# A change to a kernel

A Trainium2 kernel in raw Bass. Each change is traced through the code before it is run; then its result is given, and at the end why.

## The inputs

From the reference program:

~~~python
kernel_name = 'mk_xattn_seq_d2_seqx_r4_5fe2f9'
~~~

The reference program's inputs, by name, type and shape:

~~~text
x: float32 [32, 256, 256]
ctx_1024: float32 [32, 120, 256]
L0_xattn_Wq: float32 [256, 256]
L0_xattn_bq: float32 [256]
L0_xattn_Wk: float32 [256, 256]
L0_xattn_bk: float32 [256]
L0_xattn_Wv: float32 [256, 256]
L0_xattn_bv: float32 [256]
L0_xattn_Wo: float32 [256, 256]
L0_xattn_bo: float32 [256]
L0_xattn_W1: float32 [256, 1024]
L0_xattn_b1: float32 [1024]
L0_xattn_W2: float32 [1024, 256]
L0_xattn_b2: float32 [256]
L0_xattn_ln_q_g: float32 [256]
L0_xattn_ln_q_b: float32 [256]
L0_xattn_ln_ff_g: float32 [256]
L0_xattn_ln_ff_b: float32 [256]
L1_xattn_gamma: float32 [256]
L1_xattn_beta: float32 [256]
~~~

## The kernel

This version passes the check below. Parts that the changes do not touch are left out, as marked.

~~~python
from collections import namedtuple
from contextlib import ExitStack
import concourse.bass as bass
from concourse import mybir
F32 = mybir.dt.float32
F32R = mybir.dt.float32r
ALU = mybir.AluOpType
ACT = mybir.ActivationFunctionType
AX = mybir.AxisListType
Batch = namedtuple("Batch", "half slot")
def number(b):
    return 2 * b.half + b.slot
def done(b, per=1, k=None):
    return per * number(b) + (per if k is None else k)
def wait(eng, sem, count):
    if not isinstance(count, int) or count > 0:
        eng.wait_ge(sem, count)
def build(nc, x, ctx, Wq, bq, Wk, bk, Wv, bv, Wo, bo, W1, b1, W2, b2,
          ln_q_g, ln_q_b, ln_ff_g, ln_ff_b, gamma, beta, out):
    P = 128
    B, LQ, D = x.shape
    LK = ctx.shape[1]
    FF = W1.shape[1]
    H = 16
    DH = D // H
    QT = LQ // P
    KD = D // P
    PAIRS = H // 2
    NU = FF // (2 * P)
    BANK = 512
    VW = 32
    KVW = D + 2
    PARTS = 3
    LN_EPS = 1e-5
    Z_EPS = 1e-6
    SCALE = float(DH) ** -0.5
    assert QT == 2 and KD == 2 and B % 2 == 0 and B >= 10 and QT * D == BANK and SCALE == 0.25
    es = ExitStack()
    with es:
        def sb(name, shape, dt=F32):
            return es.enter_context(nc.sbuf_tensor(name, shape, dt))
        def sem(name):
            return es.enter_context(nc.semaphore(name))
        wq_hi, wq_lo = sb("wq_hi", [P, KD, D], F32R), sb("wq_lo", [P, KD, D], F32R)
        wk_hi, wk_lo = sb("wk_hi", [P, KD, D], F32R), sb("wk_lo", [P, KD, D], F32R)
        wv_hi, wv_lo = sb("wv_hi", [P, KD, D], F32R), sb("wv_lo", [P, KD, D], F32R)
        wo_hi, wo_lo = sb("wo_hi", [P, KD, D], F32R), sb("wo_lo", [P, KD, D], F32R)
        w1_hi, w1_lo = sb("w1_hi", [P, KD, FF], F32R), sb("w1_lo", [P, KD, FF], F32R)
        w2_hi, w2_lo = sb("w2_hi", [P, FF // P, D], F32R), sb("w2_lo", [P, FF // P, D], F32R)
        cols = sb("cols", [P, 7, KD])
        bq_sum, bq_col, q_gain = sb("bq_sum", [P, KD]), sb("bq_col", [P, KD]), sb("q_gain", [P, KD])
        b1_raw, b1_col, b1_half = (sb(n, [P, FF // P]) for n in ("b1_raw", "b1_col", "b1_half"))
# ... lines 53 to 97 left out
        mean_rstd, mean_shift = sb("mean_rstd", [P, QT]), sb("mean_shift", [P, QT])
        wq_raw = hn
        rows = probs[0:1].rearrange("o h q -> o (h q)")[:, 0:4 * D]
        w1_in = act_f[:].rearrange("p u (i n) -> p (u i n)", i=2).rearrange("p (k n) -> p k n", k=KD)
        w2_in = x2_tiles[:].rearrange("p i t e -> p (i t e)").rearrange("p (c n) -> p c n", n=D)
        wqkvo_in = x3_tiles[:].rearrange("p i t e -> p (i t e)").rearrange("p (i k n) -> p i k n", i=4, k=KD)
        S = es.enter_context(nc.psum_tensor("S", [P, 4, BANK], F32))
        X = es.enter_context(nc.psum_tensor("X", [P, 4, BANK], F32))
        wq_loaded, wkv_loaded, small_loaded, w2_loaded, dense_small_loaded = (
            sem(n) for n in ("wq_loaded", "wkv_loaded", "small_loaded", "w2_loaded", "dense_small_loaded"))
        gain_loaded, wo_w1_loaded = sem("gain_loaded"), sem("wo_w1_loaded")
        passed, ones_set, wq_ordered, fixed_set, ident_set = (
            sem(n) for n in ("passed", "ones_set", "wq_ordered", "fixed_set", "ident_set"))
        k_fixed = sem("k_fixed")
        bq_ps, b1_ps, rows_ps, w_hid, dense_hid, gain_set, bq_set, proj_set = (
            sem(n) for n in ("bq_ps", "b1_ps", "rows_ps", "w_hid", "dense_hid", "gain_set", "bq_set", "proj_set"))
        bv_spread, b1_set, dense_set = (sem(n) for n in ("bv_spread", "b1_set", "dense_set"))
        x_loaded = [sem(f"x_loaded{i}") for i in range(2)]
# ... lines 116 to 138 left out
        SMALL_COUNT, DENSE_SMALL_COUNT, FIXED_COUNT = 16 * 5, 16 * 8, 4
        block = es.enter_context(nc.Block())
        def periods(eng, period, set_up_projections=None):
            def line(n):
                return [Batch(m // 2, m % 2) if 0 <= m < B else None for m in (n + 1, n, n - 1, n - 2, n - 3, n - 4)]
            for n in range(-1, 6):
                period(eng, *line(n))
                if n == -1 and set_up_projections is not None:
                    set_up_projections()
            with eng.Fori(0, B // 2 - 4) as j:
                period(eng, Batch(j + 3, 1), Batch(j + 3, 0), Batch(j + 2, 1), Batch(j + 2, 0), Batch(j + 1, 1), Batch(j + 1, 0))
                period(eng, Batch(j + 4, 0), Batch(j + 3, 1), Batch(j + 3, 0), Batch(j + 2, 1), Batch(j + 2, 0), Batch(j + 1, 1))
            for n in range(B - 2, B + 4):
                period(eng, *line(n))
        raw, permuted = "p (g j r) -> p g r j", "p (g r j) -> p g r j"
        def chunks(w, order):
            return [w[:, k].rearrange(order, g=KD, r=2 * DH) for k in range(KD)]
        def settled(eng):
            eng.sem_inc(passed)
        def is_first(b):
            return isinstance(b.half, int) and b == Batch(0, 0)
        @block.sync
        def _(sp):
            def load_x(b):
                wait(sp, x_bo_set, number(b) - 1)
                sp.dma_start(xs[:, b.slot], x[bass.ds(number(b), 1)].rearrange("b (t p) d -> p (b t) d", p=P)
                             ).then_inc(x_loaded[b.slot], 16)
            def load_c(b):
                for sem_ in (cT_ps, k_phi_set, c_split):
                    wait(sp, sem_, number(b) - 1)
                sp.dma_start(cs[:, b.slot], ctx[bass.ds(number(b), 1)].rearrange("b k d -> k (b d)")
                             ).then_inc(c_loaded[b.slot], 16)
            def load_weight(dst, w, sem_):
                sp.dma_start(dst, w.rearrange("(k p) n -> p k n", p=P)).then_inc(sem_, 16)
            def load_columns(i, v, sem_):
                sp.dma_start(cols[:, i], v.rearrange("(k p) -> p k", p=P), allow_slow_non_contiguous=True).then_inc(sem_, 16)
            load_weight(wqkvo_in[:, 0], Wq, wq_loaded)
            load_x(Batch(0, 0))
            load_c(Batch(0, 0))
            load_columns(3, ln_q_g, gain_loaded)
            load_columns(4, ln_q_b, small_loaded)
            load_weight(wqkvo_in[:, 1], Wk, wkv_loaded)
            load_weight(wqkvo_in[:, 2], Wv, wkv_loaded)
            for i, v in enumerate((bq, bk)):
                for g in range(KD):
                    sp.dma_start(cols[:, i, g:g + 1], v[g * P:(g + 1) * P].rearrange("(j r o) -> r j o", r=2 * DH, o=1),
                                 allow_slow_non_contiguous=True).then_inc(small_loaded, 16)
            load_x(Batch(0, 1))
            load_c(Batch(0, 1))
            load_weight(wqkvo_in[:, 3], Wo, wo_w1_loaded)
            load_weight(w1_in, W1, wo_w1_loaded)
            for i, v in ((2, bv), (5, ln_ff_g), (6, ln_ff_b)):
# ... lines 191 to 196 left out
            def store(d):
                sp.wait_ge(y_out_set, done(d))
                sp.dma_start(out[bass.ds(number(d), 1)].rearrange("b (t p) d -> p (b t) d", p=P), y_out
                             ).then_inc(stored, 16)
            def period(sp, g, f, a, b, d, e):
                new = g is not None and not (isinstance(g.half, int) and g.half == 0)
                if new:
                    load_x(g)
                if a is not None:
                    sp.wait_ge(maxT_set, done(a))
                    sp.dma_start(q_stack[96:100].bitcast(F32), max_T[:].bitcast(F32)).then_inc(max_stacked, 16)
                if new:
                    load_c(g)
                if f is not None:
                    if is_first(f):
                        sp.wait_ge(k_fixed, 3)
                    if a is not None:
                        sp.wait_ge(st_ps, done(a, PAIRS))
                        settled(sp)
                    sp.wait_ge(k_split, done(f))
                    settled(sp)
                    for part, src in enumerate((k_hi, k_lo, k_hi)):
                        for ab in range(2):
                            r = 32 * part + DH * ab
                            sp.dma_start(k_stack[r:r + DH, ab].bitcast(F32), src[64 * ab:64 * ab + 64].bitcast(F32)
                                         ).then_inc(k_stacked, 16)
                    sp.wait_ge(q_split, done(f))
                    for part, src in enumerate((q_hi, q_hi, q_lo)):
                        sp.dma_start(q_stack[32 * part:32 * part + 32].bitcast(F32), src[:].bitcast(F32)
                                     ).then_inc(q_stacked, 16)
                if e is not None:
                    store(e)
            periods(sp, period)
            sp.wait_ge(stored, 16 * B)
        K_DMAS, Q_DMAS = PARTS * 2, PARTS
        @block.tensor
        def _(pe):
            def split_mm(out_, stat, mov, n):
                parts = [(c, s, m) for c in range(n) for s, m in ((0, 1), (1, 0), (0, 0))]
                for i, (c, s, m) in enumerate(parts):
                    last = nc.tensor.matmul(out_, stat(c, s), mov(c, m), start=(i == 0), stop=(i == len(parts) - 1))
                return last
            pe.wait_ge(wq_ordered, 1)
            pe.wait_ge(small_loaded, SMALL_COUNT)
            for m in range(KD):
                for k in range(KD):
                    last = nc.tensor.matmul(S[:, 3, m:m + 1], wq_raw[:, k, m * P:(m + 1) * P], cols[:, 4, k:k + 1],
                                            start=(k == 0), stop=(k == KD - 1))
            last.then_inc(bq_ps, 1)
            pe.wait_ge(ident_set, 2)
            pe.wait_ge(bq_set, 2)
            def ffn_bias():
                pe.wait_ge(wo_w1_loaded, 16 * 2)
                pe.wait_ge(dense_small_loaded, DENSE_SMALL_COUNT)
                for m in range(FF // P):
                    for k in range(KD):
                        last = nc.tensor.matmul(S[:, 0, m:m + 1], w1_in[:, k, m * P:(m + 1) * P], cols[:, 6, k:k + 1],
                                                start=(k == 0), stop=(k == KD - 1))
                last.then_inc(b1_ps, 1)
            def spread_rows():
                pe.wait_ge(bv_spread, 1)
                for k in range(KD):
                    nc.tensor.matmul(S[:, 2, 0:D], bv_wide[:, k], wqkvo_in[:, 3, k], start=(k == 0), stop=False)
                nc.tensor.matmul(S[:, 2, 0:D], ones[0:1, 0:P], rows[:, 0:D], start=False, stop=True)
                for i, o in ((1, S[:, 2, D:2 * D]), (2, S[:, 3, 0:D]), (3, S[:, 3, D:2 * D])):
                    last = nc.tensor.matmul(o, ones[0:1, 0:P], rows[:, i * D:(i + 1) * D], start=True, stop=True)
                last.then_inc(rows_ps, 1)
            def rows_to_columns(out_, src):
                for k in range(KD):
                    for t in range(QT):
                        last = nc.tensor.transpose(out_[:, k * LQ + t * P:k * LQ + (t + 1) * P],
                                                   src[:, t, k * P:(k + 1) * P], ident[:])
                return last
            def context_columns(f, a, d, e):
                pe.wait_ge(c_loaded[f.slot], 16 * (f.half + 1))
                if e is not None:
                    pe.wait_ge(x2_set, done(e))
                elif d is not None:
                    pe.wait_ge(x1_set, done(d))
                elif a is not None:
                    pe.wait_ge(cT_split, done(a))
                for k in range(KD):
                    last = nc.tensor.transpose(X[:, 0, k * LK:(k + 1) * LK], cs[:, f.slot, k * P:(k + 1) * P],
                                               ident[0:LK, 0:LK])
                last.then_inc(cT_ps, 1)
            def q_phi_columns(e, a):
                pe.wait_ge(q_phi_set, done(e))
                if a is not None:
                    pe.wait_ge(q_split, done(a))
                rows_to_columns(X[:, 1], q_phi).then_inc(qpT_ps, 1)
            def attention_rows(b):
                pe.wait_ge(aug_set, done(b, 2))
                pe.wait_ge(probs_set, done(b, PAIRS))
                for t in range(QT):
                    for G in range(H // 4):
                        last = nc.tensor.transpose(S[:, t, G * P:(G + 1) * P], aug[:, G, t * P:(t + 1) * P], ident[:])
                last.then_inc(aug_ps, 1)
            def project_v(f, a, b):
                pe.wait_ge(cT_split, done(f))
                if b is not None:
                    pe.wait_ge(aug_set, done(b, 2))
                elif a is not None:
                    pe.wait_ge(v_copied, done(a))
                split_mm(X[0:LK, 3, 0:D], lambda c, s: (cT_hi, cT_lo)[s][:, c],
                         lambda c, m: (wv_hi, wv_lo)[m][:, c], KD).then_inc(v_ps, 1)
            def linear_attention(e, b):
                pe.wait_ge(qpT_split, done(e))
                pe.wait_ge(kv_split, done(e, KD))
                if b is not None:
                    pe.wait_ge(probs_set, done(b, PAIRS))
                else:
                    pe.wait_ge(x3_set, number(e))
                for t in range(QT):
                    split_mm(S[:, 2 + t, 0:KVW], lambda c, s: (qpT_hi, qpT_lo)[s][:, c, t * P:(t + 1) * P],
                             lambda c, m: (kv_hi, kv_lo)[m][:, e.slot, c], KD).then_inc(la_ps, 1)
            def ffn_up(d, b, f, u, i):
# ... lines 313 to 325 left out
                for n, (c, s, v) in enumerate(parts):
                    last = nc.tensor.matmul(o, (w1_hi, w1_lo)[s][:, c, m * P:(m + 1) * P], (hT_hi, hT_lo)[v][:, c],
                                            start=(n == 0), stop=(n == len(parts) - 1))
                if i == 1:
                    last.then_inc(f1_ps, 1)
            def scores(a, b, e, t, half):
                if t == 0 and half == 0:
                    pe.wait_ge(k_stacked, 16 * K_DMAS * done(a))
                    pe.wait_ge(q_stacked, 16 * Q_DMAS * done(a))
                    if b is not None:
                        pe.wait_ge(cn_set, done(b))
                if t == 0 and half == 1 and e is not None:
                    pe.wait_ge(x3_set, done(e))
                if t > 0:
                    pe.wait_ge(max_set, done(a, 2 * QT, 2 * (t - 1) + half + 1))
                for p in range(half * PAIRS // 2, (half + 1) * PAIRS // 2):
                    last = nc.tensor.matmul(S[:, p // 2, (p % 2) * 2 * LK:(p % 2 + 1) * 2 * LK],
                                            q_stack[0:96, p, t * P:(t + 1) * P],
                                            k_stack[0:96, :, p], start=True, stop=True)
                last.then_inc(s_ps, 1)
            def attention_columns(b, f, d, e):
                pe.wait_ge(cn_set, done(b))
                if f is not None:
                    pe.wait_ge(cT_split, done(f))
                elif e is not None:
                    pe.wait_ge(x2_set, done(e))
                rows_to_columns(X[:, 0], cn).then_inc(cnT_ps, 1)
            def project_k(f, a, e):
                pe.wait_ge(cT_split, done(f))
                if e is not None:
                    pe.wait_ge(qpT_split, done(e))
                elif a is not None:
                    pe.wait_ge(q_split, done(a))
                for g in range(KD):
                    last = split_mm(X[:, 1, g * LK:(g + 1) * LK],
                                    lambda c, s: (wk_hi, wk_lo)[s][:, c, g * P:(g + 1) * P],
                                    lambda c, m: (cT_hi, cT_lo)[m][:, c], KD)
                last.then_inc(k_ps, 1)
            def project_o(b):
                pe.wait_ge(cnT_split, done(b))
                for t in range(QT):
                    last = split_mm(X[:, 0, t * D:(t + 1) * D], lambda c, s: (cnT_hi, cnT_lo)[s][:, c, t * P:(t + 1) * P],
                                    lambda c, m: (wo_hi, wo_lo)[m][:, c], KD)
                last.then_inc(wo_ps, 1)
            def max_columns(a):
                pe.wait_ge(max_set, done(a, 2 * QT))
                pe.wait_ge(max_split, done(a))
                for t in range(QT):
                    last = nc.tensor.transpose(S[0:4 * PAIRS, 0, t * P:(t + 1) * P], max_parts[:, t].bitcast(F32), ident[:])
                last.then_inc(maxT_ps, 1)
            def x_columns(f):
                pe.wait_ge(xn_set, done(f))
                pe.wait_ge(k_split, done(f))
                rows_to_columns(X[:, 1], xn).then_inc(xT_ps, 1)
            def project_q(f):
                pe.wait_ge(xT_split, done(f))
                for g in range(KD):
                    last = split_mm(X[:, 1, g * LQ:(g + 1) * LQ],
                                    lambda c, s: (wq_hi, wq_lo)[s][:, c, g * P:(g + 1) * P],
                                    lambda c, m: (xT_hi, xT_lo)[m][:, c], KD)
                last.then_inc(q_ps, 1)
            def hidden_columns(b, a):
                pe.wait_ge(hn_set, done(b))
                if a is not None:
                    pe.wait_ge(max_set, done(a, 2 * QT, 2 * QT - 1))
                rows_to_columns(S[:, 1], hn).then_inc(hT_ps, 1)
            def linear_state(b, d, f):
                pe.wait_ge(kp_split, done(b))
                pe.wait_ge(c_split, done(b))
                if d is not None:
                    pe.wait_ge(hid_set, done(d, NU))
                elif f is not None:
                    pe.wait_ge(v_copied, done(f))
                for c in range(KD):
                    split_mm(X[:, 2 + c, 0:KVW], lambda _, s: (kp_hi, kp_lo)[s][:, c * P:(c + 1) * P],
                             lambda _, m: (c_hi, c_lo)[m][:], 1).then_inc(kv_ps, 1)
            def ffn_down(d, b, e, u, t):
# ... lines 403 to 408 left out
                for i in range(2):
                    for s, v in ((0, 1), (1, 0), (0, 0)):
                        lo = i * LQ + t * P
                        last = nc.tensor.matmul(X[:, 0, t * D:(t + 1) * D], (a_hi, a_lo)[s][:, u, lo:lo + P],
                                                (w2_hi, w2_lo)[v][:, 2 * u + i],
                                                start=(u == 0 and t == 0 and i == 0 and (s, v) == (0, 1)),
# ... lines 415 to 417 left out
            def scores_T(a, b, p):
                if p == 0:
                    pe.wait_ge(max_stacked, 16 * done(a))
                    pe.wait_ge(maxT_set, done(a))
                    if b is not None:
                        pe.wait_ge(hT_split, done(b))
                if p >= 4:
                    pe.wait_ge(probs_set, done(a, PAIRS, p - 3))
                for ab in range(2):
                    last = nc.tensor.matmul(S[0:LK, p % 4, ab * LQ:(ab + 1) * LQ], k_stack[0:100, ab, p],
                                            q_stack[0:100, p], start=True, stop=True)
                last.then_inc(st_ps, 1)
            def attend(a, b, f, G):
# ... lines 431 to 437 left out
                for c in range(4):
                    h = 4 * G + c
                    last = nc.tensor.matmul(X[32 * c:32 * c + VW, 2 + G // 2, (G % 2) * LQ:(G % 2 + 1) * LQ],
                                            v_aug[:, a.slot, h], probs[:, h], start=True, stop=True)
                if G % 2 == 1:
                    last.then_inc(pv_ps, 1)
            def period(pe, g, f, a, b, d, e):
                def up(u):
                    if d is not None:
                        ffn_up(d, b, f, u, 0)
                        ffn_up(d, b, f, u, 1)
                def down(u, tiles=range(QT)):
                    if d is not None:
                        for t in tiles:
                            ffn_down(d, b, e, u, t)
                if f is not None:
                    context_columns(f, a, d, e)
                    if is_first(f):
                        pe.wait_ge(proj_set, 1)
                if e is not None:
                    q_phi_columns(e, a)
                if b is not None:
                    attention_rows(b)
                if f is not None:
                    project_v(f, a, b)
                if e is not None:
                    linear_attention(e, b)
                up(0)
                if b is not None:
                    attention_columns(b, f, d, e)
                if f is not None:
                    project_k(f, a, e)
                if a is not None:
                    if is_first(a):
                        pe.wait_ge(dense_set, 1)
                    scores(a, b, e, 0, 0)
                    scores(a, b, e, 0, 1)
                up(1)
                if b is not None:
                    project_o(b)
                if a is not None:
                    scores(a, b, e, 1, 0)
                    scores(a, b, e, 1, 1)
                up(2)
                if f is not None:
                    x_columns(f)
                    if is_first(f):
                        ffn_bias()
                up(3)
                if b is not None:
                    hidden_columns(b, a)
                down(0)
                if a is not None:
                    max_columns(a)
                if f is not None:
                    project_q(f)
                    if is_first(f):
                        spread_rows()
                down(1)
                if b is not None:
                    linear_state(b, d, f)
                if a is not None:
                    for p in range(4):
                        scores_T(a, b, p)
                down(2)
                if a is not None:
                    scores_T(a, b, 4)
                    scores_T(a, b, 5)
                down(3)
                if a is not None:
                    scores_T(a, b, 6)
                    scores_T(a, b, 7)
                    for G in range(H // 4):
                        attend(a, b, f, G)
            periods(pe, period)
        @block.scalar
        def _(act):
            def columns_hi(dst, bank):
                return nc.scalar.copy(dst[:], X[:, bank].rearrange("p (k q) -> p k q", k=KD))
            def dense_hi():
                act.wait_ge(wo_w1_loaded, 16 * 2)
                act.wait_ge(dense_small_loaded, DENSE_SMALL_COUNT)
                nc.scalar.copy(wo_hi[:], wqkvo_in[:, 3]).then_inc(dense_hid, 1)
                for k in range(KD):
                    nc.scalar.activation(w1_hi[:, k], w1_in[:, k], ACT.Identity, scale=cols[:, 5, k:k + 1]
                                         ).then_inc(dense_hid, 1)
                act.wait_ge(w2_loaded, 16)
                nc.scalar.activation(w2_hi[:], w2_in, ACT.Identity, scale=0.5).then_inc(dense_hid, 1)
            def period(act, g, f, a, b, d, e):
                def copy_attention(i):
                    act.wait_ge(pv_ps, done(b, 2, i + 1))
                    nc.scalar.copy(aug[:, 2 * i:2 * i + 2], X[:, 2 + i].rearrange("p (g q) -> p g q", g=2)
                                   ).then_inc(aug_set, 1)
                def hidden_hi(u):
                    if d is not None:
                        act.wait_ge(*((act01_set, done(d, 2, u + 1)) if u < 2 else (act23_set, done(d, 2, u - 1))))
                        if u == 0:
                            wait(act, f2_ps, number(d))
                        nc.scalar.copy(a_hi[:, u], act_f[:, u]).then_inc(a_hid, 1)
                def gate(u):
                    if d is not None:
                        act.wait_ge(f1_ps, done(d, NU, u + 1))
                        wait(act, *((act23_set, 2 * number(d) + u - 1) if u < 2 else (act01_set, done(d, 2, u - 1))))
                        halves = [(slice(i * LQ, (i + 1) * LQ), slice(2 * u + i, 2 * u + i + 1)) for i in range(2)]
                        for q, m in halves:
                            nc.scalar.activation(th[:, u % 2, q], X[:, 2 + u % 2, q], ACT.Tanh, bias=b1_half[:, m], scale=0.5)
                        for q, m in halves:
                            last = nc.scalar.activation(hid[:, u % 2, q], X[:, 2 + u % 2, q], ACT.Identity, bias=b1_col[:, m])
                        last.then_inc(hid_set, 1)
                if e is not None:
                    act.wait_ge(x2_mined, done(e))
                    wait(act, q_phi_set, number(e))
                    nc.scalar.activation(x2_exp, x2_min, ACT.Exp).then_inc(x2_exped, 1)
                if b is not None:
                    wait(act, aug_ps, number(b))
                    copy_attention(0)
                    copy_attention(1)
                if f is not None:
                    act.wait_ge(cT_ps, done(f))
                    wait(act, k_ps, number(f))
                    nc.scalar.copy(cT_hi[:], X[:, 0, 0:KD * LK].rearrange("p (k q) -> p k q", k=KD)).then_inc(cT_hid, 1)
                if e is not None:
                    act.wait_ge(qpT_ps, done(e))
                    wait(act, la_ps, QT * number(e))
                    columns_hi(qpT_hi, 1).then_inc(qpT_hid, 1)
                if f is not None:
                    act.wait_ge(v_ps, done(f))
                    wait(act, pv_ps, 2 * (number(f) - 1))
                    for g_ in range(KD):
                        last = nc.scalar.copy(
                            v_aug[:, f.slot].rearrange("k (j g a) w -> k g j a w", g=KD, a=2)[:, g_, :, :, 0:DH],
                            X[0:LK, 3, g_ * P:(g_ + 1) * P].rearrange("k (j a e) -> k j a e", a=2, e=DH))
                    last.then_inc(v_copied, 1)
                if a is not None:
                    act.wait_ge(c_loaded[a.slot], 16 * (a.half + 1))
                    nc.scalar.activation(c_min[:], cs[:, a.slot], ACT.Relu, scale=-1.0).then_inc(c_mined, 1)
                    act.wait_ge(c_mined, done(a))
                    wait(act, k_phi_set, number(a))
                    nc.scalar.activation(c_exp[:], c_min[:], ACT.Exp, scale=-1.0).then_inc(c_exped, 1)
                if b is not None:
                    act.wait_ge(cnT_ps, done(b))
                    wait(act, wo_ps, number(b))
                    columns_hi(cnT_hi, 0).then_inc(cnT_hid, 1)
                gate(0)
                if f is not None:
                    act.wait_ge(k_ps, done(f))
                    wait(act, k_stacked, 16 * K_DMAS * number(f))
                    for g_ in range(KD):
                        nc.scalar.activation(k_hi[:, g_], X[:, 1, g_ * LK:(g_ + 1) * LK], ACT.Identity,
                                             bias=cols[:, 1, g_:g_ + 1]).then_inc(k_hid, 1)
                gate(1)
                hidden_hi(0)
                gate(2)
                if f is not None:
                    act.wait_ge(xT_ps, done(f))
                    wait(act, q_ps, number(f))
                    columns_hi(xT_hi, 1).then_inc(xT_hid, 1)
                    if is_first(f):
                        dense_hi()
                if b is not None:
                    act.wait_ge(hT_ps, done(b))
                    wait(act, f1_ps, NU * number(b))
                    nc.scalar.copy(hT_hi[:], S[:, 1].rearrange("p (k q) -> p k q", k=KD)).then_inc(hT_hid, 1)
                hidden_hi(1)
                gate(3)
                hidden_hi(2)
                hidden_hi(3)
                if f is not None:
                    act.wait_ge(q_ps, done(f))
                    wait(act, q_stacked, 16 * Q_DMAS * number(f))
                    for g_ in range(KD):
                        nc.scalar.activation(q_hi[:, g_], X[:, 1, g_ * LQ:(g_ + 1) * LQ], ACT.Identity,
                                             bias=bq_col[:, g_:g_ + 1]).then_inc(q_hid, 1)
                if b is not None:
                    wait(act, la_ps, QT * (number(b) - 1))
                    for c in range(KD):
                        act.wait_ge(kv_ps, done(b, KD, c + 1))
                        nc.scalar.copy(kv_hi[:, b.slot, c], X[:, 2 + c, 0:KVW]).then_inc(kv_hid, 1)
                if a is not None:
                    if is_first(a):
                        act.wait_ge(rows_ps, 1)
                    wait(act, pv_ps, 2 * number(a))
                    for p in range(PAIRS):
                        act.wait_ge(st_ps, done(a, PAIRS, p + 1))
                        nc.scalar.activation(probs[:, 2 * p:2 * p + 2], S[0:LK, p % 4].rearrange("k (h q) -> k h q", h=2),
                                             ACT.Exp).then_inc(probs_set, 1)
            act.wait_ge(wq_ordered, 1)
            act.wait_ge(gain_set, 1)
            for k in range(KD):
                last = nc.scalar.activation(wq_hi[:, k], wq_raw[:, k], ACT.Identity, scale=q_gain[:, k:k + 1])
            last.then_inc(w_hid, 1)
            act.wait_ge(wkv_loaded, 16 * 2)
            for dst, src in zip(chunks(wk_hi, permuted), chunks(wqkvo_in[:, 1], raw)):
                last = nc.scalar.copy(dst, src)
            last.then_inc(w_hid, 1)
            nc.scalar.copy(wv_hi[:], wqkvo_in[:, 2]).then_inc(w_hid, 1)
            act.wait_ge(bq_set, 2)
            act.wait_ge(fixed_set, FIXED_COUNT)
            act.wait_ge(small_loaded, SMALL_COUNT)
            periods(act, period)
        @block.vector
        def _(dve):
            V = nc.vector
            V.memset(ones[:], 1.0).then_inc(ones_set, 1)
            dve.wait_ge(wq_loaded, 16)
            for dst, src in zip(chunks(wq_raw, permuted), chunks(wqkvo_in[:, 0], raw)):
                last = V.tensor_copy(dst, src)
            last.then_inc(wq_ordered, 1)
            dve.wait_ge(gain_loaded, 16)
            V.tensor_scalar(q_gain[:], cols[:, 3], SCALE, None, ALU.mult).then_inc(gain_set, 1)
            def set_up_projections():
                dve.wait_ge(small_loaded, SMALL_COUNT)
                dve.wait_ge(gain_set, 1)
                dve.wait_ge(w_hid, 1)
                for k in range(KD):
                    V.scalar_tensor_tensor(out=wq_lo[:, k], in0=wq_raw[:, k], scalar=q_gain[:, k:k + 1],
                                           in1=wq_hi[:, k].bitcast(F32), op0=ALU.mult, op1=ALU.subtract)
                dve.wait_ge(bq_ps, 1)
                V.tensor_tensor(bq_sum[:], S[:, 3, 0:KD], cols[:, 0], ALU.add).then_inc(bq_set, 1)
                dve.wait_ge(bq_set, 1)
                V.tensor_scalar(bq_col[:], bq_sum[:], SCALE, None, ALU.mult).then_inc(bq_set, 1)
                dve.wait_ge(wkv_loaded, 16 * 2)
                dve.wait_ge(w_hid, 2)
                for dst, src, hi in zip(chunks(wk_lo, permuted), chunks(wqkvo_in[:, 1], raw), chunks(wk_hi, permuted)):
                    V.tensor_tensor(dst, src, hi.bitcast(F32), ALU.subtract)
                dve.wait_ge(w_hid, 3)
                V.tensor_tensor(wv_lo[:], wqkvo_in[:, 2], wv_hi[:].bitcast(F32), ALU.subtract).then_inc(proj_set, 1)
            def max_row_ones():
                dve.wait_ge(fixed_set, 1)
                V.memset(k_stack[96:98, 0].bitcast(F32), 1.0).then_inc(k_fixed, 1)
                V.memset(k_stack[96:100, 1].bitcast(F32), 1.0).then_inc(k_fixed, 1)
                dve.wait_ge(k_fixed, 2)
                V.memset(k_stack[96:98, 1].bitcast(F32), 0.0).then_inc(k_fixed, 1)
            def spread_bv():
                dve.wait_ge(dense_small_loaded, DENSE_SMALL_COUNT)
                for k in range(KD):
                    last = V.tensor_scalar(bv_wide[:, k], ones[:, 0:P], cols[:, 2, k:k + 1], None, ALU.mult)
                last.then_inc(bv_spread, 1)
            def dense_lo():
                dve.wait_ge(dense_hid, 1)
                V.tensor_tensor(wo_lo[:], wqkvo_in[:, 3], wo_hi[:].bitcast(F32), ALU.subtract)
                for k in range(KD):
                    dve.wait_ge(dense_hid, 2 + k)
                    V.scalar_tensor_tensor(out=w1_lo[:, k], in0=w1_in[:, k], scalar=cols[:, 5, k:k + 1],
                                           in1=w1_hi[:, k].bitcast(F32), op0=ALU.mult, op1=ALU.subtract)
                dve.wait_ge(dense_hid, 4)
                V.scalar_tensor_tensor(out=w2_lo[:], in0=w2_in, scalar=0.5, in1=w2_hi[:].bitcast(F32), op0=ALU.mult,
                                       op1=ALU.subtract)
            def dense_rows():
                dve.wait_ge(b1_ps, 1)
                V.tensor_tensor(b1_col[:], S[:, 0, 0:FF // P], b1_raw[:], ALU.add).then_inc(b1_set, 1)
                dve.wait_ge(b1_set, 1)
                V.tensor_scalar(b1_half[:], b1_col[:], 0.5, None, ALU.mult)
                dve.wait_ge(rows_ps, 1)
                V.tensor_copy(bo_all[:], S[:, 2, 0:D])
                V.tensor_copy(b2_all[:], S[:, 2, D:2 * D])
                V.tensor_copy(gamma_all[:], S[:, 3, 0:D])
                V.tensor_copy(beta_all[:], S[:, 3, D:2 * D]).then_inc(dense_set, 1)
            def row_stats(i, src, stat_sem):
                for t in range(QT):
                    last = V.bn_stats(stats[:, i, t], src[:, t])
                last.then_inc(stat_sem, 1)
            def mean_variance(i, stat_sem, mv_sem, b):
                dve.wait_ge(stat_sem, done(b))
                settled(dve)
                for t in range(QT):
                    last = V.bn_aggr(mv[:, i, t], stats[:, i, t])
                last.then_inc(mv_sem, 1)
            def norm_apply(i, dst, src):
                for t in range(QT):
                    last = V.tensor_scalar(dst[:, t], src[:, t], mv[:, i, t, 0:1], rstd[:, i, t:t + 1],
                                           ALU.subtract, ALU.mult)
                return last
            def lo_part(dst, src, hi):
                return V.tensor_tensor(dst, src, hi.bitcast(F32), ALU.subtract)
            def bank(b):
                return X[:, b].rearrange("p (k q) -> p k q", k=KD)
            def flat(tile):
                return tile.rearrange("p t e -> p (t e)")
            def maxima(a, t, half):
                dve.wait_ge(s_ps, done(a, 2 * QT, 2 * t + half + 1))
                banks = slice(2 * half, 2 * half + 2)
                V.tensor_reduce(neg_max[:, t].rearrange("p (b h) -> p b h", b=4)[:, banks],
                                S[:, banks, 0:4 * LK].rearrange("p b (h k) -> p b h k", h=4),
                                axis=AX.X, op=ALU.max, negate=True).then_inc(max_set, 1)
            def hidden(d, u):
                dve.wait_ge(hid_set, done(d, NU, u + 1))
                wait(dve, a_split, NU * number(d))
                V.scalar_tensor_tensor(out=act_f[:, u], in0=th[:, u % 2], scalar=1.0, in1=hid[:, u % 2],
                                       op0=ALU.add, op1=ALU.mult).then_inc(act23_set, 1)
            def residual_out(e):
                dve.wait_ge(la_ps, done(e, QT))
                V.tensor_scalar(z_den[:], S[:, 2:4, D], Z_EPS, None, ALU.add).then_inc(z_set, 1)
                dve.wait_ge(z_set, done(e))
                V.reciprocal(z_inv[:], z_den[:]).then_inc(z_inved, 1)
                dve.wait_ge(z_inved, done(e))
                wait(dve, y_set, number(e))
                for t in range(QT):
                    last = V.scalar_tensor_tensor(out=x3[:, t], in0=S[:, 2 + t, 0:D], scalar=z_inv[:, t:t + 1],
                                                  in1=x2[:, t], op0=ALU.mult, op1=ALU.add)
                last.then_inc(x3_set, 1)
# ... lines 739 to 751 left out
            def normalise_x(f):
                dve.wait_ge(rstd1, done(f))
                wait(dve, xT_ps, number(f))
                norm_apply(0, xn, xs[:, f.slot]).then_inc(xn_set, 1)
            def elu_x2(e, f):
                dve.wait_ge(f2_ps, done(e))
                dve.wait_ge(x1_b2_set, done(e))
                V.tensor_tensor(x2, bank(0), x1_b2[:, e.slot], ALU.add).then_inc(x2_set, 1)
                dve.wait_ge(x2_set, done(e))
                wait(dve, x2_exped, number(e))
                V.tensor_scalar(x2_min, x2, 0.0, None, ALU.min).then_inc(x2_mined, 1)
                if f is not None:
                    normalise_x(f)
                dve.wait_ge(x2_exped, done(e))
                wait(dve, qpT_ps, number(e))
                V.scalar_tensor_tensor(out=flat(q_phi), in0=flat(x2_exp), scalar=-1.0, in1=flat(x2), op0=ALU.add,
                                       op1=ALU.max).then_inc(q_phi_set, 1)
            def period(dve, g, f, a, b, d, e):
                if e is not None:
                    elu_x2(e, f)
                elif f is not None:
                    normalise_x(f)
                if f is not None:
                    dve.wait_ge(cT_hid, done(f))
                    lo_part(cT_lo[:], X[:, 0, 0:KD * LK].rearrange("p (k q) -> p k q", k=KD), cT_hi[:]).then_inc(cT_split, 1)
                    if is_first(f):
                        max_row_ones()
                    if a is not None and is_first(a):
                        dense_rows()
                if e is not None:
                    dve.wait_ge(qpT_hid, done(e))
                    lo_part(qpT_lo[:], bank(1), qpT_hi[:]).then_inc(qpT_split, 1)
                if b is not None:
                    attention_out(b)
                if e is not None:
                    residual_out(e)
                if b is not None:
                    dve.wait_ge(cnT_hid, done(b))
                    lo_part(cnT_lo[:], bank(0), cnT_hi[:]).then_inc(cnT_split, 1)
                if a is not None:
                    maxima(a, 0, 0)
                    maxima(a, 0, 1)
                if f is not None:
                    dve.wait_ge(k_hid, done(f, KD))
                    for c in range(KD):
                        last = V.scalar_tensor_tensor(out=k_lo[:, c], in0=X[:, 1, c * LK:(c + 1) * LK],
                                                      scalar=cols[:, 1, c:c + 1], in1=k_hi[:, c].bitcast(F32), op0=ALU.add,
                                                      op1=ALU.subtract)
                    last.then_inc(k_split, 1)
                if b is not None:
                    dve.wait_ge(wo_ps, done(b))
                    dve.wait_ge(x_bo_set, done(b))
                    wait(dve, x1_b2_set, number(b))
                    V.tensor_tensor(x1[:], bank(0), x_bo[:], ALU.add).then_inc(x1_set, 1)
                    dve.wait_ge(x1_set, done(b))
                    row_stats(1, x1, stat2)
                if b is not None:
                    mean_variance(1, stat2, mv2, b)
                if a is not None:
                    maxima(a, 1, 0)
                if b is not None:
                    dve.wait_ge(rstd2, done(b))
                    wait(dve, hT_ps, number(b))
                    norm_apply(1, hn, x1).then_inc(hn_set, 1)
                if a is not None:
                    maxima(a, 1, 1)
                if a is not None:
                    dve.wait_ge(max_set, done(a, 2 * QT))
                    wait(dve, maxT_ps, number(a))
                    part = max_parts[:].rearrange("p t (a l m) -> p l t m a", a=2, l=2)
                    neg = neg_max[:].rearrange("p t (m a) -> p t m a", a=2)
                    for t in range(QT):
                        last = V.tensor_copy(part[:, 0, t], neg[:, t])
                    last.then_inc(max_hid, 1)
                    dve.wait_ge(max_hid, done(a))
                    for t in range(QT):
                        last = lo_part(part[:, 1, t], neg[:, t], part[:, 0, t])
                    last.then_inc(max_split, 1)
                if f is not None:
                    dve.wait_ge(xT_hid, done(f))
                    lo_part(xT_lo[:], bank(1), xT_hi[:]).then_inc(xT_split, 1)
                    if is_first(f):
                        spread_bv()
                        dense_lo()
                if a is not None:
                    dve.wait_ge(maxT_ps, done(a))
                    wait(dve, max_stacked, 16 * number(a))
                    V.tensor_copy(max_T[:], S[0:4 * PAIRS, 0, 0:LQ]).then_inc(maxT_set, 1)
                if d is not None:
                    hidden(d, 2)
                if b is not None:
                    dve.wait_ge(hT_hid, done(b))
# ... lines 844 to 855 left out
                if f is not None:
                    dve.wait_ge(q_hid, done(f, KD))
                    for c in range(KD):
                        last = V.scalar_tensor_tensor(out=q_lo[:, c], in0=X[:, 1, c * LQ:(c + 1) * LQ],
                                                      scalar=bq_col[:, c:c + 1], in1=q_hi[:, c].bitcast(F32), op0=ALU.add,
                                                      op1=ALU.subtract)
                    last.then_inc(q_split, 1)
                if b is not None:
# ... lines 864 to 883 left out
        def _(pool):
            G = nc.gpsimd
# ... lines 886 to 897 left out
            def inverse_deviation(i, mv_sem, var_sem, rstd_sem, b):
                pool.wait_ge(mv_sem, done(b))
                settled(pool)
                G.tensor_scalar(var_eps[:, i], mv[:, i, :, 1], 1.0, LN_EPS, ALU.mult, ALU.add).then_inc(var_sem, 1)
                pool.wait_ge(var_sem, done(b))
                G.tensor_tensor(rstd[:, i], var_eps[:, i], minus_half[:], ALU.pow).then_inc(rstd_sem, 1)
# ... lines 904 to 925 left out
            def period(pool, g, f, a, b, d, e):
                def hidden_lo(u):
                    if d is not None:
                        pool.wait_ge(a_hid, done(d, NU, u + 1))
                        if u == 0:
                            wait(pool, f2_ps, number(d))
                        G.tensor_tensor(a_lo[:, u], act_f[:, u], a_hi[:, u].bitcast(F32), ALU.subtract).then_inc(a_split, 1)
                def hidden(u):
                    if d is not None:
                        pool.wait_ge(hid_set, done(d, NU, u + 1))
                        settled(pool)
                        G.tensor_scalar(th[:, u], th[:, u], 1.0, 1.0, ALU.mult, ALU.add).then_inc(plus_set, 1)
                        pool.wait_ge(plus_set, done(d, 2, u + 1))
                        wait(pool, a_split, NU * number(d))
                        G.tensor_tensor(act_f[:, u], th[:, u], hid[:, u], ALU.mult).then_inc(act01_set, 1)
# ... lines 941 to 945 left out
                if a is not None:
                    if is_first(a):
                        pool.wait_ge(dense_set, 1)
                    pool.wait_ge(x_loaded[a.slot], 16 * (a.half + 1))
# ... lines 950 to 956 left out
                if a is not None:
# ... lines 958 to 961 left out
                    pool.wait_ge(c_hid, done(a))
                    G.tensor_tensor(c_lo[:, 0:D], cs[:, a.slot], c_hi[:, 0:D].bitcast(F32), ALU.subtract).then_inc(c_split, 1)
                if b is not None:
                    pool.wait_ge(x1_set, done(b))
# ... lines 966 to 974 left out
_INS = ['x', 'ctx_1024', 'L0_xattn_Wq', 'L0_xattn_bq', 'L0_xattn_Wk', 'L0_xattn_bk', 'L0_xattn_Wv', 'L0_xattn_bv',
        'L0_xattn_Wo', 'L0_xattn_bo', 'L0_xattn_W1', 'L0_xattn_b1', 'L0_xattn_W2', 'L0_xattn_b2', 'L0_xattn_ln_q_g',
        'L0_xattn_ln_q_b', 'L0_xattn_ln_ff_g', 'L0_xattn_ln_ff_b', 'L1_xattn_gamma', 'L1_xattn_beta']
def kernel(**inputs):
# ... lines 979 to 984 left out
    for name in _INS:
        a = _np.ascontiguousarray(inputs[name])
        arrays[f"in_{name}_dram"] = a
        args.append(nc.dram_tensor(f"in_{name}_dram", a.shape, _mybir.dt.from_np(a.dtype), kind="ExternalInput").ap())
    args.append(nc.dram_tensor("out_0_dram", inputs["x"].shape, _mybir.dt.float32, kind="ExternalOutput").ap())
# ... lines 990 to 993 left out
~~~

## The check

Each version is built for the chip and then run in the instruction-level simulator with its race detector on. The run must end, and the outputs must be finite and agree with the reference within bounds. A version can fail by a data race, a semaphore race, a deadlock, NaN or inf, wrong values, a read of memory that it has not written, or a refusal by the build. The simulator fills memory that was never written with NaN and refuses most reads of bytes that still belong to an earlier tile. The race detector takes semaphore waits and drains, with what follows from them, as order. Queue order serves between TensorE's matmuls and transposes, except in the row-tile case below; on another engine it does not order a compute instruction's write after an earlier compute instruction's read, whatever the distance. It also counts as data races, when nothing orders them, two engines on one PSUM bank and 32-partition quadrant, reads included; two matmuls from different row tiles of one tiling mode into one bank and quadrant; and two Pool instructions in which different Q7 cores both read or both write the same 16 partitions, the cores being counted from each operand's start partition. A wait on an engine's compute instruction covers its earlier compute instructions. Most reads of SBUF or PSUM bytes last written under another tensor's name are refused, padding included.

## Change 1, to the kernel above

~~~diff
--- before.py
+++ after.py
@@ -236,15 +236,15 @@
                 for i, (c, s, m) in enumerate(parts):
                     last = nc.tensor.matmul(out_, stat(c, s), mov(c, m), start=(i == 0), stop=(i == len(parts) - 1))
                 return last
-            pe.wait_ge(wq_ordered, 1)
-            pe.wait_ge(small_loaded, SMALL_COUNT)
-            for m in range(KD):
-                for k in range(KD):
-                    last = nc.tensor.matmul(S[:, 3, m:m + 1], wq_raw[:, k, m * P:(m + 1) * P], cols[:, 4, k:k + 1],
-                                            start=(k == 0), stop=(k == KD - 1))
-            last.then_inc(bq_ps, 1)
             pe.wait_ge(ident_set, 2)
-            pe.wait_ge(bq_set, 2)
+            def query_bias():
+                pe.wait_ge(wq_ordered, 1)
+                pe.wait_ge(small_loaded, SMALL_COUNT)
+                for m in range(KD):
+                    for k in range(KD):
+                        last = nc.tensor.matmul(S[:, 3, m:m + 1], wq_raw[:, k, m * P:(m + 1) * P], cols[:, 4, k:k + 1],
+                                                start=(k == 0), stop=(k == KD - 1))
+                last.then_inc(bq_ps, 1)
             def ffn_bias():
                 pe.wait_ge(wo_w1_loaded, 16 * 2)
                 pe.wait_ge(dense_small_loaded, DENSE_SMALL_COUNT)
@@ -480,6 +480,8 @@
                     scores(a, b, e, 1, 1)
                 up(2)
                 if f is not None:
+                    if is_first(f):
+                        query_bias()
                     x_columns(f)
                     if is_first(f):
                         ffn_bias()
@@ -490,6 +492,8 @@
                 if a is not None:
                     max_columns(a)
                 if f is not None:
+                    if is_first(f):
+                        pe.wait_ge(bq_set, 2)
                     project_q(f)
                     if is_first(f):
                         spread_rows()
@@ -582,6 +586,8 @@
                 if f is not None:
                     act.wait_ge(k_ps, done(f))
                     wait(act, k_stacked, 16 * K_DMAS * number(f))
+                    if is_first(f):
+                        act.wait_ge(small_loaded, SMALL_COUNT)
                     for g_ in range(KD):
                         nc.scalar.activation(k_hi[:, g_], X[:, 1, g_ * LK:(g_ + 1) * LK], ACT.Identity,
                                              bias=cols[:, 1, g_:g_ + 1]).then_inc(k_hid, 1)
@@ -605,6 +611,8 @@
                 if f is not None:
                     act.wait_ge(q_ps, done(f))
                     wait(act, q_stacked, 16 * Q_DMAS * number(f))
+                    if is_first(f):
+                        act.wait_ge(bq_set, 2)
                     for g_ in range(KD):
                         nc.scalar.activation(q_hi[:, g_], X[:, 1, g_ * LQ:(g_ + 1) * LQ], ACT.Identity,
                                              bias=bq_col[:, g_:g_ + 1]).then_inc(q_hid, 1)
@@ -631,9 +639,7 @@
                 last = nc.scalar.copy(dst, src)
             last.then_inc(w_hid, 1)
             nc.scalar.copy(wv_hi[:], wqkvo_in[:, 2]).then_inc(w_hid, 1)
-            act.wait_ge(bq_set, 2)
             act.wait_ge(fixed_set, FIXED_COUNT)
-            act.wait_ge(small_loaded, SMALL_COUNT)
             periods(act, period)
         @block.vector
         def _(dve):
@@ -646,6 +652,13 @@
             dve.wait_ge(gain_loaded, 16)
             V.tensor_scalar(q_gain[:], cols[:, 3], SCALE, None, ALU.mult).then_inc(gain_set, 1)
             def set_up_projections():
+                dve.wait_ge(wkv_loaded, 16 * 2)
+                dve.wait_ge(w_hid, 2)
+                for dst, src, hi in zip(chunks(wk_lo, permuted), chunks(wqkvo_in[:, 1], raw), chunks(wk_hi, permuted)):
+                    V.tensor_tensor(dst, src, hi.bitcast(F32), ALU.subtract)
+                dve.wait_ge(w_hid, 3)
+                V.tensor_tensor(wv_lo[:], wqkvo_in[:, 2], wv_hi[:].bitcast(F32), ALU.subtract).then_inc(proj_set, 1)
+            def set_up_query():
                 dve.wait_ge(small_loaded, SMALL_COUNT)
                 dve.wait_ge(gain_set, 1)
                 dve.wait_ge(w_hid, 1)
@@ -656,12 +669,6 @@
                 V.tensor_tensor(bq_sum[:], S[:, 3, 0:KD], cols[:, 0], ALU.add).then_inc(bq_set, 1)
                 dve.wait_ge(bq_set, 1)
                 V.tensor_scalar(bq_col[:], bq_sum[:], SCALE, None, ALU.mult).then_inc(bq_set, 1)
-                dve.wait_ge(wkv_loaded, 16 * 2)
-                dve.wait_ge(w_hid, 2)
-                for dst, src, hi in zip(chunks(wk_lo, permuted), chunks(wqkvo_in[:, 1], raw), chunks(wk_hi, permuted)):
-                    V.tensor_tensor(dst, src, hi.bitcast(F32), ALU.subtract)
-                dve.wait_ge(w_hid, 3)
-                V.tensor_tensor(wv_lo[:], wqkvo_in[:, 2], wv_hi[:].bitcast(F32), ALU.subtract).then_inc(proj_set, 1)
             def max_row_ones():
                 dve.wait_ge(fixed_set, 1)
                 V.memset(k_stack[96:98, 0].bitcast(F32), 1.0).then_inc(k_fixed, 1)
@@ -793,11 +800,15 @@
                     maxima(a, 0, 1)
                 if f is not None:
                     dve.wait_ge(k_hid, done(f, KD))
+                    if is_first(f):
+                        dve.wait_ge(small_loaded, SMALL_COUNT)
                     for c in range(KD):
                         last = V.scalar_tensor_tensor(out=k_lo[:, c], in0=X[:, 1, c * LK:(c + 1) * LK],
                                                       scalar=cols[:, 1, c:c + 1], in1=k_hi[:, c].bitcast(F32), op0=ALU.add,
                                                       op1=ALU.subtract)
                     last.then_inc(k_split, 1)
+                    if is_first(f):
+                        set_up_query()
                 if b is not None:
                     dve.wait_ge(wo_ps, done(b))
                     dve.wait_ge(x_bo_set, done(b))
~~~

### Trace

1. Hunks in order.
- PE prologue: the bias matmuls (`wq_raw`, `cols[:, 4]` into `S[:, 3, 0:2]`, inc `bq_ps`) become `query_bias()`. `pe.wait_ge(bq_set, 2)` leaves the prologue and `ident_set` stays.
- PE period: `query_bias()` runs before the first `x_columns`.
- PE period: `bq_set` 2 is awaited before the first `project_q`.
- ACT: `small_loaded` 80 before the first `k_hi`.
- ACT: `bq_set` 2 before the first `q_hi`.
- ACT prologue: both of those waits are removed and `fixed_set` stays.
- DVE: `set_up_projections` keeps only `wk_lo`, `wv_lo`, `proj_set`. The `wq_lo`, `bq_sum`, `bq_col` part becomes `set_up_query`.
- DVE period: `small_loaded` before the first `k_lo`, then `set_up_query()` after `k_split`.

2. When the new calls run. `line(n)` for n = -1 gives g = Batch(0,0) and f = None. For n = 0, f = Batch(0,0) and a, b, d, e are None. For n = 1, f = Batch(0,1). `is_first` demands an int half equal to Batch(0,0), so inside `Fori` it is false, and the epilogue batches have larger halves. Each new call therefore runs exactly once, at n = 0, on all three engines. Neither `bq_ps` nor `bq_set` can be incremented again.

3. Is there a cycle at n = 0? PE issues `context_columns` (c_loaded), then waits `proj_set` 1.
- DVE raises `proj_set` after n = -1 from `wkv_loaded` 32 and `w_hid` 2 and 3. ACT raises those after `gain_set` and `wkv_loaded`. No PE result is needed.
- PE then runs `project_v` and `project_k` on `cT_split` 1, which DVE gives after `cT_hid`, which ACT gives after `cT_ps`.
- PE reaches `query_bias`, needing `wq_ordered` 1 (DVE prologue) and `small_loaded` 80, pure DMA. It raises `bq_ps`.
- ACT takes `k_ps` 1, then `small_loaded`, and writes `k_hi`. DVE takes `k_hid` 2, writes `k_lo`, raises `k_split`, and only then enters `set_up_query`, whose only PE wait is `bq_ps` 1.
- PE's `x_columns` needs `k_split` 1, which is raised before DVE may block on `bq_ps`.

The chain is acyclic up to here.

4. The second half of that period. PE runs `ffn_bias` on DMA counts alone, then waits `bq_set` 2. DVE gives 1 on `bq_sum`, waits for it, then gives 2 on `bq_col`. `project_q` waits `xT_split`: DVE needs `xT_hid`, ACT needs `xT_ps`, which PE has already issued. ACT's `dense_hi` follows with DMA waits; DVE's `dense_lo` follows `xT_lo` and waits on `dense_hid`. ACT then needs `q_ps` 1 and `bq_set` 2, both reachable. SP waits `k_fixed` 3, `k_split` and `q_split` for batch 0, none before its weight loads. `SMALL_COUNT` is 16*5: `ln_q_b` plus two halves each of bq and bk is five DMAs, so 80 is reached. No hang is seen.

5. PSUM bank S 3. `query_bias` writes `S[:, 3, 0:1]` and `S[:, 3, 1:2]`, and DVE reads `S[:, 3, 0:KD]` after `bq_ps` 1. Could PE write that bank during the read? The PE work in between is X bank 1 (`x_columns`) and S bank 0 (`ffn_bias`). `spread_rows`, which writes S 2 and 3, comes after `pe.wait_ge(bq_set, 2)`, and `bq_set` 1 already follows the read. With a and b None there are no `scores`, no `attention_rows` and no ACT access to S. `dense_rows` is at n = 1. The second `start` clears the bits of bank 3, but the Trainium skill's PSUM page says that clears bits and not data, and the first column's two-matmul group is finished. The bank is clean.

6. X bank 1 around the new spot: `k_lo` reads it and PE's transposes wait `k_split`. `set_up_query` does not read X, so its position after the increment opens nothing.

7. `wq_raw` is `hn` and now lives longer. Its next printed writer is `norm_apply(1, hn, x1)`, first at n = 2. Its readers are ACT `wq_hi` (DVE waits `w_hid` 1 and more), PE `query_bias` (DVE waits `bq_ps` 1), and DVE `wq_lo`. For the last, the page on VectorE warns that the pipeline drain is no fence on the same engine. `dve.wait_ge(bq_set, 1)` stands on the later `bq_sum`, so it covers the `wq_lo` reads. The earlier read-after-write of `wq_raw` and `q_gain` on DVE is closed by `dve.wait_ge(gain_set, 1)`, which moved along with the block.

8. Weights read by PE. `project_k` and `project_v` read wk and wv hi and lo: `proj_set` is on the last DVE op, which follows `w_hid` 3, so ACT's copies are covered transitively. `project_q` reads `wq_lo` and `wq_hi`: `bq_set` 2 covers DVE's earlier `wq_lo` and, through `w_hid` 1, ACT's `wq_hi`.

9. The removed ACT waits. ACT reads `cols[:, 1]` in `k_hi`: now guarded by `small_loaded`. It reads `bq_col` in `q_hi`: guarded by `bq_set` 2. Other ACT work before those is `cT_hi`, `v_aug` (still behind `fixed_set`) and `xT_hi`; none reads `cols` or the bias columns. `dense_hi` has its own waits. Later batches inherit the one-time waits on the same queue.

10. DVE's reads. `k_lo` reads `cols[:, 1]`, guarded by the new line. `q_lo` reads `bq_col`, which DVE itself wrote: `dve.wait_ge(q_hid, ...)` follows ACT's `bq_set` 2 wait, so the write is ordered. `bq_sum` reads `cols[:, 0]` after `small_loaded`.

11. The removed PE wait. `ident` is covered by `ident_set`; `rows` by `dense_small_loaded` inside `ffn_bias`; `ones` and `bv_wide` by `bv_spread`. `cols[:, 4]` and `wq_raw` have their waits inside `query_bias`.

12. Semaphore values: `w_hid` is now awaited as 2, 3, then 1, harmless for a rising count with one incrementer. Operand shapes and dtypes are unchanged from the moved text, so legality does not shift. Some SBUF declarations, the DVE tail with its `periods` call, and parts of the Pool code are left out.

13. Every moved block carries its waits or meets replacements. The riskiest new access is `spread_rows` writing S bank 3 after the late bias read, closed by `pe.wait_ge(bq_set, 2)` before `project_q`. Next is the longer life of `wq_raw` in `hn`, closed by `bq_ps` and `bq_set` 1. The forecast is a pass, the residue lying in the unprinted lines.

Verdict before the run: it passes the check (chance of passing: 92 in 100).

### Result

The version passed the check.

## Why change 1 passed

A near version deadlocked:

~~~text
DeadlockException: Deadlock detected!
simulate(): machine quiescent with 44 timeline(s) still parked — deadlock:
  core 0 I-3412: parked on SemWait { wait: SyncWait { sync_type: semaphore, id: 119, ant_name: Some("bq_set"), wait_mode: sem_ge_imm, wait_value: Some(2), wait_reg: None }, receive_overhead_ns: 4 }
  core 0 I-381: parked on SemWait { wait: SyncWait { sync_type: semaphore, id: 169, ant_name: Some("cT_split"), wait_mode: sem_ge_imm, wait_value: Some(1), wait_reg: None }, receive_overhead_ns: 29 }
  core 0 
~~~

From that version to this one:

~~~diff
--- before.py
+++ after.py
@@ -587,4 +587,6 @@
                     act.wait_ge(k_ps, done(f))
                     wait(act, k_stacked, 16 * K_DMAS * number(f))
+                    if is_first(f):
+                        act.wait_ge(small_loaded, SMALL_COUNT)
                     for g_ in range(KD):
                         nc.scalar.activation(k_hi[:, g_], X[:, 1, g_ * LK:(g_ + 1) * LK], ACT.Identity,
@@ -610,4 +612,6 @@
                     act.wait_ge(q_ps, done(f))
                     wait(act, q_stacked, 16 * Q_DMAS * number(f))
+                    if is_first(f):
+                        act.wait_ge(bq_set, 2)
                     for g_ in range(KD):
                         nc.scalar.activation(q_hi[:, g_], X[:, 1, g_ * LQ:(g_ + 1) * LQ], ACT.Identity,
@@ -636,7 +640,5 @@
             last.then_inc(w_hid, 1)
             nc.scalar.copy(wv_hi[:], wqkvo_in[:, 2]).then_inc(w_hid, 1)
-            act.wait_ge(bq_set, 2)
             act.wait_ge(fixed_set, FIXED_COUNT)
-            act.wait_ge(small_loaded, SMALL_COUNT)
             periods(act, period)
         @block.vector
~~~

The riskiest spot is the order of waits, because the query bias now runs in the middle of the first period. PE reaches `query_bias()` only after `project_v` and `project_k`, both of which wait `cT_split` for batch 0. DVE raises `cT_split` after `cT_hid`, which ACT raises inside `periods(act, period)`.

The near version still had `act.wait_ge(bq_set, 2)` ahead of that call. ACT could then never copy `cT_hi`, DVE could not raise `cT_split`, PE could not reach `query_bias`, and `bq_ps` and so `bq_set` never came. The message shows two links of that ring: a wait on `bq_set` for 2 and one on `cT_split` for 1. It names no engine, so ACT and PE respectively are likely.

In the passing version ACT waits `bq_set` just before the first `q_hi`, after `cT_hi`, `k_hi` and `xT_hi`. By then DVE has issued the op that raises `k_split` and entered `set_up_query`, and PE has issued `query_bias`, whose own waits are only `wq_ordered` and `small_loaded`. In the kernel before the change the early wait was harmless, since PE issued the bias matmuls in its prologue.

The deciding rule comes from the code: a wait on a queue holds everything behind it. S bank 3 stays safe because `pe.wait_ge(bq_set, 2)` precedes `spread_rows`.

The trace in hindsight. The forecast was right. Steps 3 and 4 decided it: they follow `cT_hid` to `cT_split` to `project_k` to `query_bias`, and place ACT's `bq_set` wait after `xT_hid`. Step 9 lists the removed ACT waits with their replacements; it does not say that leaving `bq_set` in the prologue would close a ring, which the near run shows. On recount, five small DMAs give 80, `bq_set` reaches 2 once, and `hn` is first rewritten at n = 2. Step 11 rests on left-out lines for the load of `rows`. The pass settles, for the simulator, the doubt of step 13 about unprinted lines; a chip was not run.

To carry over. When a setup block moves from an engine's prologue into its first period, check every other engine's prologue for a wait on that block's result, and follow whether the block's new place depends on work queued behind that wait.
